# A change to a kernel

A Trainium2 kernel in raw Bass. Each change is traced through the code before it is run; then its result is given, and at the end why.

## The inputs

The reference program's inputs, by name, type and shape:

~~~text
x: float32 [4, 128, 512]
ctx_512: float32 [4, 2048, 256]
L0_xattn_Wq: float32 [512, 512]
L0_xattn_bq: float32 [512]
L0_xattn_Wk: float32 [256, 512]
L0_xattn_bk: float32 [512]
L0_xattn_Wv: float32 [256, 512]
L0_xattn_bv: float32 [512]
L0_attn_D: float32 [512]
L0_attn_Lambda_re: float32 [64]
L0_attn_Lambda_im: float32 [64]
L0_attn_log_dt: float32 [512]
L0_attn_W_re: float32 [512, 64]
L0_attn_W_im: float32 [512, 64]
L0_ffn_w_gate: float32 [512, 8]
L0_ffn_b_gate: float32 [8]
L0_ffn_W1: float32 [8, 512, 2048]
L0_ffn_b1: float32 [8, 2048]
L0_ffn_W2: float32 [8, 2048, 512]
L0_ffn_b2: float32 [8, 512]
~~~

## The kernel

This version passes the check below. Parts that the changes do not touch are left out, as marked.

~~~python
from contextlib import ExitStack
import concourse.bass as bass
from concourse import mybir
F32 = mybir.dt.float32
F32R = mybir.dt.float32r
I32 = mybir.dt.int32
U32 = mybir.dt.uint32
ALU = mybir.AluOpType
ACT = mybir.ActivationFunctionType
AX = mybir.AxisListType.X
P = 128
NB, LQ, D = 4, 128, 512
LK, DC = 2048, 256
NS = 64
NE, DM = 8, 2048
DCH, CCH, MCH = D // P, DC // P, DM // P
KCH = LK // P
NQ = 4
# ... lines 19 to 34 stand in the diff
TABLES = {}
_at = 0
for _name, _n in (("ident", P), ("ones", P), ("cos_f", P), ("sin_f", P), ("cos_t", P), ("sin_t", P),
                  ("pick", P + BL - 1), ("own", HG), ("token", NB), ("earlier", P), ("iota", P), ("blocks", NB), ("rank_e", NE),
                  ("before_e", (NE + 1) * NE)):
# ... lines 40 to 46 stand in the diff
T0, T1, T2, O_BANK = 4, 5, 6, 7
H_BANK, T_BANK, Y_BANK = (4, 5), (6, 7), 0
FILLS = [(S_BANK[d], ("wqk", d)) for d in range(DCH)]
FILLS += [((T0, T1, T2, O_BANK)[b], ("xnT", b)) for b in range(NB)] + [(S_BANK[3], ("bias",))]
# ... lines 51 to 72 left out
def perceiver_layer(nc, x, ctx, ctx_turned, wq_t, wkb_t, bkq, wv, bv, log_dt, w_ri, lam, d_skip,
                    w_gate, b_gate, w1, b1, w2, b2, times, tables, out):
    sorted_rows = nc.dram_tensor("sorted_rows", ((NB + 1) * P, D + 2), F32, kind="Internal").ap()
    with ExitStack() as stack:
        def sb(name, shape, dt=F32):
            return stack.enter_context(nc.sbuf_tensor(name, shape, dt))
        def sem(name):
            return stack.enter_context(nc.semaphore(name))
        bank = stack.enter_context(nc.psum_tensor("bank", [P, 8, 512], F32))
# ... lines 82 to 91 stand in the diff
        hbuf = sb("hbuf", [P, 1024])
        late = sb("late", [P, 5 * D])
        kfreq = late[:, 0:2 * D].rearrange("p (k h) -> p k h", k=2)
        wri = late[:, 2 * D:4 * D].rearrange("p (k h) -> p k h", k=2)
        dt_sb = late[:, 4 * D:5 * D]
        xs_t = late[:].rearrange("p (c n) -> p c n", c=DCH)
        small_at = next_at()
        small = sb("small", [P, 1024])
        tab = sb("tab", [P, TABLE_COLS])
# ... lines 101 to 105 left out
        ident, ones = table("ident"), table("ones")
# ... lines 107 to 131 left out
        def steps_of(first, last):
            return slice(HG * first, HG * last)
        wk_at = 4 * D - DCH * WK
        wk_sb = late[:, wk_at:4 * D].rearrange("p (e c) -> p e c", e=DCH)
        spectra = [[half[:, i * D:(i + 1) * D] for i in range(4)] for half in (work[:, 2048:4096], probs)]
        xn2_t = wri[:, 1, :].rearrange("p (c n) -> p c n", c=DCH)
        wv_sb = hbuf[:].rearrange("p (c n) -> p c n", c=CCH)
        round_v = small[:].rearrange("p (a h) -> p a h", h=D)
        by_group = small[:].rearrange("p (g n) -> p g n", n=2 * HG)
# ... lines 141 to 158 stand in the diff
        _next = [0]
        def col(n):
            _next[0] += n
            assert _next[0] <= COLS
            return cols[:, _next[0] - n:_next[0]]
        lam_c, decay, times_c = col(2), col(1), col(AH + BL + 3)
        step_l, phase_c = times_c[:, 0:AH + BL], times_c[:, AH + BL:]
        step_mag, step_ph = col(AH + BL), step_l
        bn6, mv = col(6), col(2 * NB)
        rstd, var_eps, m_half = col(NB), col(NB), col(NB)
        bkq_sb = col(2 * DCH).rearrange("p (e k) -> p e k", k=2)
        bkq_prod, bkq_sum = col(DCH), col(1)
        qbias, wqb, q_bk = col(3), col(DCH), col(NB)
        row_stats, nbias = col(2 * NB * NQ), col(NB)
        qmax, rsum = row_stats[:, 0:NB * NQ], row_stats[:, NB * NQ:]
# ... lines 174 to 179 stand in the diff
            return tab[:, rt0 + i:rt0 + i + n]
        lmax = route(0, 4)
        lsub = route(4, 32).rearrange("p (b e) -> p b e", e=NE)
# ... lines 183 to 187 left out
        prob = x_ext[:, :, D:D + 1].rearrange("p b o -> p (b o)")
# ... lines 189 to 191 left out
        nwin = tab[:, rt1 + 32:rt1 + 40]
# ... lines 193 to 201 left out
        win_i = icols[:, 0:NE + 1]
        off_i = icols[:, 9:17]
# ... lines 204 to 207 left out
        filled = [sem(f"bank{k}_filled") for k in range(8)]
        drained = [sem(f"bank{k}_drained") for k in range(8)]
        place_loaded = [sem(f"place{k}_loaded") for k in range(NSLOT)]
# ... lines 211 to 218 left out
        b2_loaded = [sem(f"b2_{i}_loaded") for i in range(NB2)]
# ... lines 220 to 232 left out
        xn1_ready, bkq_ready, rmax_ready = sem("xn1_ready"), sem("bkq_ready"), sem("rmax_ready")
        u_ready, xn2_ready = sem("u_ready"), sem("xn2_ready")
        xn2_hi_ready, xn2_lo_ready = sem("xn2_hi_ready"), sem("xn2_lo_ready")
# ... lines 236 to 254 stand in the diff
            b, n = FILL_NO[what]
            eng.wait_ge(filled[b], n)
        def after_read(eng, what):
            b, n = FILL_NO[what]
            eng.wait_ge(drained[b], n)
        def may_fill(eng, what):
            b, n = FILL_NO[what]
            if n > 1:
                eng.wait_ge(drained[b], n - 1)
            return bank[:, b, :]
        def did_fill(ins, what):
            ins.then_inc(filled[FILL_NO[what][0]], 1)
        def may_read(eng, what):
            after_fill(eng, what)
            return bank[:, FILL_NO[what][0], :]
        def did_read(ins, what):
            ins.then_inc(drained[FILL_NO[what][0]], 1)
        def sorted_tokens(eng, c, copy):
# ... lines 273 to 307 stand in the diff
            sp.dma_start(dt_sb, log_dt.partition_broadcast(P)).then_inc(params_loaded, 16)
            sp.dma_start(wk_sb, wkb_t.rearrange("(e p) c -> p e c", p=P)).then_inc(qk_loaded, 16)
            def load_wq(d):
                sp.dma_start(wq_sb[:, :, d * P:(d + 1) * P],
                             wq_t[:, d * P:(d + 1) * P].rearrange("(e p) c -> p e c", p=P)).then_inc(wq_loaded[d], 16)
            def load_x(b):
                sp.dma_start(x_sb[:, b, :], x[b * P:(b + 1) * P, :]).then_inc(x_loaded[b], 16)
# ... lines 315 to 322 left out
            sp.dma_start(tab[:], tables).then_inc(tab_loaded, 16)
            def load_turned(b):
                sp.dma_start(ctx_t[b], ctx_turned[b].rearrange("(c p) n -> p c n", p=P)) \
                    .then_inc(place_loaded[2 * (b % 2)], 16)
            def load_context(b):
                sp.dma_start(ring[:, 2 * (b % 2) + 1, :], ctx[b].rearrange("(p k) c -> p (k c)", p=P)) \
                    .then_inc(place_loaded[2 * (b % 2) + 1], 16)
            load_turned(0)
            load_context(0)
            sp.dma_start(wv_sb, wv.rearrange("(c p) n -> p c n", p=P)).then_inc(wv_loaded, 16)
# ... lines 333 to 335 left out
            sp.dma_start(wri, w_ri.rearrange("k n h -> n k h")).then_inc(wri_loaded, 16)
            sp.dma_start(d_sb, d_skip).then_inc(d_loaded, 16)
            after_fill(sp, ("s", 0, NQ - 1))
            load_turned(2)
            after_fill(sp, ("s", 1, NQ - 1))
            load_turned(3)
            after_fill(sp, ("pv", 0))
            load_context(2)
            after_fill(sp, ("pv", 1))
# ... lines 345 to 351 stand in the diff
                else:
                    src = w2[e].rearrange("(m p) n -> p m n", p=P)[:, (u - 2) * 8:(u - 1) * 8, :]
                    dst = place.rearrange("p (m n) -> p m n", m=8)
# ... lines 355 to 382 stand in the diff
            act.dma_start(lam_c, lam).then_inc(params_loaded, 16)
            act.dma_start(times_c, times).then_inc(params_loaded, 16)
            act.dma_start(bkq_sb, bkq.rearrange("(e p) k -> p e k", p=P)).then_inc(bkq_loaded, 16)
            act.dma_start(wg_sb[:], w_gate.rearrange("(c p) e -> p c e", p=P)).then_inc(gate_loaded, 16)
            act.dma_start(bg_sb[:], b_gate.partition_broadcast(P)).then_inc(gate_loaded, 16)
# ... lines 388 to 401 left out
            def a_sines(i):
                act.wait_ge(a_phase_ready, 2 * i + 2)
                sines = a_tab[:, :, steps_of(max(4 * i, 1), 4 * i + 4)]
                act.activation(sines, sines, ACT.Sin, scale=-TWO_PI).then_inc(a_sin_ready, 1)
            def b_sines(i):
                act.wait_ge(b_turned_ready, 2 * i + 2)
                sines = b_sin1[:, max(4 * i, 1):4 * i + 4, :]
                act.activation(sines, sines, ACT.Sin, scale=-TWO_PI).then_inc(b_sin_ready, 1)
                act.wait_ge(half_ready, 2)
                sines = b_sin2[:, max(4 * i, 1):4 * i + 4, :]
                act.activation(sines, sines, ACT.Sin, scale=-TWO_PI, bias=quarter).then_inc(b_sin_ready, 1)
# ... lines 413 to 436 left out
            def softmax_exp(b, j):
# ... lines 438 to 442 left out
                did_read(act.activation(probs[:, j * 512:(j + 1) * 512], src, ACT.Exp,
                                        bias=nbias[:, b:b + 1], accum_out=rsum[:, NQ * b + j:NQ * b + j + 1]),
# ... lines 445 to 450 left out
            def a_magnitudes(first, last):
                act.wait_ge(step_mag_ready, 1)
                for step in range(first, last):
# ... lines 454 to 457 left out
                    ins = act.activation(a_mags[i][:, :, steps_of(k, k + 1)], heads(dt_sb), ACT.Exp,
                                         scale=step_mag[:, step:step + 1])
# ... lines 460 to 524 left out
            act.activation(pick_r[:], table("pick"), ACT.Identity).then_inc(pick_ready, 1)
# ... lines 526 to 534 left out
            def rows_high(b):
                act.wait_ge(xn2_ready, b + 1)
                act.activation(xn2_hi[b], xn2[:, b, :], ACT.Identity).then_inc(xn2_hi_ready, 1)
# ... lines 538 to 540 left out
            after_fill(act, ("k3", 1))
            act.dma_start(b1_sb, b1).then_inc(bias_loaded, 16)
            act.wait_ge(lsub_ready, 1)
            act.activation(lexp, lsub, ACT.Exp).then_inc(lexp_ready, 1)
            act.wait_ge(windows_ready, 2)
            bounds = [act.value_load(win_i[0:1, e:e + 1], min_val=0, max_val=MAXW) for e in range(2)]
# ... lines 547 to 616 stand in the diff
            def link(ins):
                steps[0] += 1
                ins.then_inc(dve_step, 1)
                dve.wait_ge(dve_step, steps[0])
            dve.memset(m_half, -0.5).then_inc(half_ready, 1)
            dve.memset(quarter, TWO_PI / 4).then_inc(half_ready, 1)
            dve.wait_ge(dt_ready, 2)
            dve.tensor_scalar(step_mag, step_l, decay, -1.0, ALU.mult, ALU.mult).then_inc(step_mag_ready, 1)
            dve.tensor_scalar(step_ph, step_l, lam_c[:, 1:2], 1.0 / TWO_PI, ALU.mult, ALU.mult) \
                .then_inc(step_ph_ready, 1)
            def phases(turns, whole, n, ready):
# ... lines 628 to 631 left out
                dve.tensor_tensor(turns, whole, turns, ALU.subtract).then_inc(ready, 1)
            def a_phases(i):
                first, last = max(2 * i, 1), 2 * i + 2
                phases(a_tab[:, :, steps_of(first, last)], by_group[:, :, steps_of(0, last - first)], i + 1, a_phase_ready)
            def b_phases(i):
                first, last = max(2 * i, 1), 2 * i + 2
                phases(b_sin1[:, first:last, :], round_v[:, 0:last - first, :], AH // 2 + i + 1, b_phase_ready)
            def b_turned(i):
                dve.wait_ge(b_phase_ready, i + 1)
                dve.wait_ge(rows_sent, 32)
                here = b_sin1[:, max(2 * i, 1):2 * i + 2, :]
                dve.scalar_tensor_tensor(out=b_sin2[:, max(2 * i, 1):2 * i + 2, :], in0=here, scalar=-0.25, in1=here,
                                         op0=ALU.is_lt, op1=ALU.add).then_inc(b_turned_ready, 1)
# ... lines 645 to 669 left out
            dve.tensor_reduce(bkq_sum, bkq_prod, AX, ALU.add).then_inc(bkq_ready, 1)
# ... lines 671 to 691 left out
            def row_bias(b):
                link(dve.tensor_reduce(rmax, qmax[:, NQ * b:NQ * b + NQ], AX, ALU.max))
                link(dve.tensor_tensor(rmax_q, rmax, q_bk[:, b:b + 1], ALU.add))
                dve.tensor_tensor(nbias[:, b:b + 1], q_bk[:, b:b + 1], rmax_q, ALU.subtract).then_inc(rmax_ready, 1)
            def a_table(i):
# ... lines 697 to 699 left out
                rows = a_tab[:, :, steps_of(4 * i + first, 4 * i + 4)]
                dve.tensor_tensor(rows, rows, a_mags[i][:, :, steps_of(first, 4)], ALU.mult).then_inc(a_mags_used, 1)
# ... lines 702 to 709 left out
            def b_sum(i):
                rows = fine(i)
                return dve.tensor_tensor(b_sin1[:, rows, :], b_sin1[:, rows, :], b_sin2[:, rows, :], ALU.add)
            def b_table(i):
                rows = fine(i)
# ... lines 715 to 724 left out
                did_read(dve.tensor_tensor(dst, src[:, :, :, two, :], own, ALU.mult), ("k1", f))
# ... lines 726 to 735 left out
                did_read(dve.tensor_copy(k_time, src), ("k2",))
# ... lines 737 to 871 left out
            def rows_low(b):
                dve.wait_ge(xn2_hi_ready, b + 1)
                dve.wait_ge(xn2_ready, b + 1)
                dve.tensor_tensor(xn2_lo[b], xn2[:, b, :], xn2_hi[b], ALU.subtract).then_inc(xn2_lo_ready, 1)
# ... lines 876 to 893 left out
            dve.tensor_tensor(lsub, logits, per_e(lmax), ALU.subtract).then_inc(lsub_ready, 1)
# ... lines 895 to 898 left out
            for b in range(NB):
                link(dve.tensor_tensor(seq_before[:, b + 1, :], seq_before[:, b, :], seq_counts[:, b, :], ALU.add))
            counts = seq_before[:, NB, :]
            did_read(dve.tensor_tensor(slot_e, seq_before[:, 0:NB, :], ranks, ALU.add), ("route",))
# ... lines 903 to 909 stand in the diff
            link(dve.tensor_reduce(slot, slot_e, AX, ALU.add))
            link(dve.tensor_tensor(slot_k, slot.unsqueeze(2).to_broadcast([P, NB, NB]),
                                   table("blocks").unsqueeze(1).to_broadcast([P, NB, NB]), ALU.subtract))
            for b in range(NB):
                dve.tensor_tensor(onehot[:, b, :].rearrange("p (k s) -> p k s", k=NB),
                                  table("iota").unsqueeze(1).to_broadcast([P, NB, P]),
                                  slot_k[:, b, :].unsqueeze(2).to_broadcast([P, NB, P]), ALU.is_equal) \
                    .then_inc(onehot_ready, 1)
            link(dve.tensor_scalar(nwin, nwin, ROUND, None, ALU.add))
            link(dve.tensor_scalar(nwin, nwin, ROUND, None, ALU.subtract))
            link(dve.tensor_tensor(cum_prod, before, nwin.unsqueeze(1).to_broadcast([P, NE + 1, NE]), ALU.mult))
            link(dve.tensor_reduce(cum9, cum_prod, AX, ALU.add))
            dve.tensor_copy(win_i, cum9).then_inc(windows_ready, 1)
# ... lines 923 to 992 stand in the diff
                tiles = slice(0, NB) if k == 1 else slice((k - 2) % NB, (k - 2) % NB + 1)
                pool.wait_ge(var_ready, k)
                pool.tensor_tensor(rstd[:, tiles], var_eps[:, tiles], m_half[:, tiles], ALU.pow) \
# ... lines 996 to 999 left out
            for i in range(2):
                rows = slice(i * P // 2, (i + 1) * P // 2)
                pool.dma_start(sorted_rows[NB * P:, :][rows], pad_rows[rows]).then_inc(rows_sent, 16)
# ... lines 1003 to 1007 left out
            for b in range(NB):
                pool.wait_ge(xn1_ready, b + 1)
                pool.dma_start(x_sb[:, b, :], bv.partition_broadcast(P), accum_op=ALU.add).then_inc(bias_added_to[b], 16)
            for k in range(1, 2 * NB + 1):
                inverse_root(k + 1)
            pool.wait_ge(rows_ready, 2)
            pool.wait_ge(prob_ready, 1)
            for b in range(NB):
                pool.indirect_dma_start(sorted_rows, bass.IndirectOffsetOnAxis(ap=row_i[:, b:b + 1], axis=0),
# ... lines 1017 to 1041 stand in the diff
                return slice(c * P, (c + 1) * P)
            def keep_warm(n, row):
                for _ in range(n):
                    pe.matmul(bank[:, O_BANK, 0:row.shape[1]], row[:, 0:P], row, start=True, stop=True)
# ... lines 1046 to 1085 left out
            def scores(b, j):
                dst = may_fill(pe, ("s", b, j))
                if j == 0:
                    pe.wait_ge(place_loaded[2 * (b % 2)], 16 * (b // 2 + 1))
# ... lines 1090 to 1101 left out
            def probs_context(b, quarters=range(NQ)):
                for j in quarters:
                    if j == 0:
                        may_fill(pe, ("pv", b))
                        pe.wait_ge(place_loaded[2 * (b % 2) + 1], 16 * (b // 2 + 1))
# ... lines 1107 to 1119 left out
            def kernel_in_time():
# ... lines 1121 to 1124 left out
                pe.wait_ge(k_hi_ready, K1 // 2)
                for half in (k_hi, k_lo):
                    if half is k_lo:
                        pe.wait_ge(k_lo_ready, K1 // 2)
# ... lines 1129 to 1234 left out
            def sorting(c, batches):
                for b in batches:
                    dst = may_fill(pe, ("xs", c)) if b == 0 else bank[:, S_BANK[c], :]
                    pe.wait_ge(onehot_ready, b + 1)
                    pe.wait_ge(xn2_lo_ready, b + 1)
                    pe.matmul(dst, xn2_hi[b][:, col_slice(c)], onehot[:, b, :], start=b == 0, stop=False)
                    ins = pe.matmul(dst, xn2_lo[b][:, col_slice(c)], onehot[:, b, :], start=False, stop=b == NB - 1)
                if b == NB - 1:
                    did_fill(ins, ("xs", c))
# ... lines 1244 to 1287 stand in the diff
                pe.wait_ge(drained[b], FILL_COUNT[b])
# ... lines 1289 to 1307 stand in the diff
    def put(name, value):
        lo, hi = TABLES[name]
# ... lines 1310 to 1312 left out
    put("ident", np.eye(P))
# ... lines 1314 to 1370 left out
~~~

## The check

Each version is built for the chip and then run in the instruction-level simulator with its race detector on. The run must end, and the outputs must be finite and agree with the reference within bounds. A version can fail by a data race, a semaphore race, a deadlock, NaN or inf, wrong values, a read of memory that it has not written, or a refusal by the build. The simulator fills memory that was never written with NaN and refuses most reads of bytes that still belong to an earlier tile.

## Change 1, to the kernel above

~~~diff
--- before.py
+++ after.py
@@ -19,16 +19,15 @@
 KPQ = KCH // NQ
 AH, BL = 16, 8
 HG = P // AH
-MAXW = NE + (NB * LQ - NE) // P
-HB_CH = 4
+CT = 4
+TW = P // CT
+MAXW = NE + (NB * LQ - NE) // TW
 NB2 = 2
-NSLOT = 8
-NSPLIT = 4
-BLOCKS = (("h", 0), ("h", 1), ("h", 2), ("o", 0), ("h", 3), ("o", 1), ("o", 2), ("o", 3))
-PARTS = 2 * len(BLOCKS)
-WHOLE = (6, 14, 15)
-HALVED = PARTS - len(WHOLE)
+RING = 10
+NSLOT = RING + 1
 UNITS = 4
+HN = 1024 // CT
+HC = HN // P
 EPS = 1e-5
 ROUND = 1.5 * 2.0 ** 23
 TWO_PI = 6.283185307179586
@@ -40,7 +39,7 @@
     TABLES[_name] = (_at, _at + _n)
     _at += _n
 TABLE_COLS = _at
-COLS = 148
+COLS = 152
 K1 = 16
 WK = DC + 4
 S_BANK = [0, 1, 2, 3]
@@ -82,10 +81,12 @@
         def next_at():
             return -(-nc.sbuf_base // 32) * 32
         ring_at = next_at()
-        ring = sb("ring", [P, NSLOT + 2, 4096])
+        ring = sb("ring", [P, RING, 4096])
         x_ext = sb("x_ext", [P, NB, D + 2])
         x_sb = x_ext[:, :, 0:D]
-        x_rows_w = x_ext[:, 0, :]
+        x_rows_w = x_ext[0:TW, 0, :]
+        y_part = [x_ext[0:TW, k, 0:D] for k in (1, 2)]
+        y_sum = x_ext[0:TW, 3, 0:D]
         work_at = next_at()
         work = sb("work", [P, 4096])
         hbuf_at = next_at()
@@ -141,18 +142,16 @@
         pad_rows = work[:, 0:D + 2]
         k_time = small[:, 0:D]
         b1_sb = small[:, 0:NE * MCH].rearrange("p (e c) -> p e c", e=NE)
-        y_out = small[:, 512:1024]
-        b2_sb = [work[:, i * D:(i + 1) * D] for i in range(NB2)]
-        hid = [work[:, 2048 + i * D:2560 + i * D] for i in range(2)]
-        w_hi = nc.alloc_sbuf_tensor_at("w_hi", [P, NSPLIT, 2, 512], F32R, offset=ring_at + NSLOT * 16384)
-        w_lo = nc.alloc_sbuf_tensor_at("w_lo", [P, NSPLIT, 2, 512], F32R, offset=ring_at + (NSLOT + 1) * 16384)
-        x_hi = nc.alloc_sbuf_tensor_at("x_hi", [P, DCH, P], F32R, offset=work_at + 3072 * 4)
-        x_lo = nc.alloc_sbuf_tensor_at("x_lo", [P, DCH, P], F32R, offset=work_at + 3584 * 4)
+        xw = small[:, NE * MCH:NE * MCH + DCH * TW].rearrange("p (c n) -> p c n", c=DCH)
+        y_out = small[0:TW, 512:1024]
+        b2_sb = [tab[0:TW, P + i * D:P + (i + 1) * D] for i in range(NB2)]
+        hid = [hbuf[:, i * HN:(i + 1) * HN] for i in range(2)]
+        h_t = [hbuf[:, (2 + i) * HN:(3 + i) * HN].rearrange("p (c j n) -> p c j n", c=HC, j=CT) for i in range(2)]
+        w_hi = nc.alloc_sbuf_tensor_at("w_hi", [P, 4, 2, 512], F32R, offset=ring_at + 8 * 16384)
+        w_lo = nc.alloc_sbuf_tensor_at("w_lo", [P, 4, 2, 512], F32R, offset=ring_at + 9 * 16384)
         k_hi = w_hi[:].rearrange("p a b n -> p (a b) n")
         k_lo = nc.alloc_sbuf_tensor_at("k_lo", [P, BL, D], F32R, offset=ring_at + 6 * 16384)
         pick_r = nc.alloc_sbuf_tensor_at("pick_r", [P, P + BL - 1], F32R, offset=small_at + 512 * 4)
-        h_hi = nc.alloc_sbuf_tensor_at("h_hi", [P, 2, HB_CH, P], F32R, offset=hbuf_at)
-        h_lo = nc.alloc_sbuf_tensor_at("h_lo", [P, 2, HB_CH, P], F32R, offset=work_at + 1024 * 4)
         xn2_hi = [w_hi[:, 2 + b // 2, b % 2, :] for b in range(NB)]
         xn2_lo = [w_lo[:, 2 + b // 2, b % 2, :] for b in range(NB)]
         onehot = nc.alloc_sbuf_tensor_at("onehot", [P, NB, D], F32R, offset=work_at)
@@ -174,6 +173,8 @@
         rmax, rmax_q, rtot = col(1), col(1), col(1)
         quarter = col(1)
         spare = row_stats
+        row_cols = col(3)[0:TW]
+        row_prob, row_token, out_token = row_cols[:, 0:1], row_cols[:, 1:2].bitcast(U32), row_cols[:, 2:3].bitcast(U32)
         logits = tab[:, TABLES["pick"][0]:TABLES["pick"][0] + NB * NE].rearrange("p (b e) -> p b e", e=NE)
         rt0 = TABLES["cos_f"][0]
         def route(i, n):
@@ -236,19 +237,20 @@
         hot_ready, lsub_ready, lexp_ready = sem("hot_ready"), sem("lsub_ready"), sem("lexp_ready")
         windows_ready, rows_ready = sem("windows_ready"), sem("rows_ready")
         onehot_ready, pad_ready = sem("onehot_ready"), sem("pad_ready")
-        x_hi_ready, xw_ready = sem("x_hi_ready"), sem("xw_ready")
-        parts_used = sem("parts_used")
-        hi_ready, lo_ready = sem("hi_ready"), sem("lo_ready")
-        h_copied = [sem(f"h{p}_copied") for p in range(2)]
-        t_filled = [sem(f"t{p}_filled") for p in range(2)]
-        h_relu = [sem(f"h{p}_relu") for p in range(2)]
-        h_hi_ready = [sem(f"h{p}_hi_ready") for p in range(2)]
-        h_lo_ready = [sem(f"h{p}_lo_ready") for p in range(2)]
-        y_copied, y_added, rows_sent = sem("y_copied"), sem("y_added"), sem("rows_sent")
+        xw_ready = sem("xw_ready")
+        stages_done = sem("stages_done")
+        h_copied = [sem(f"h{s}_copied") for s in range(2)]
+        t_filled = [sem(f"t{s}_filled") for s in range(2)]
+        h_biased = [sem(f"h{s}_biased") for s in range(2)]
+        h_relu = [sem(f"h{s}_relu") for s in range(2)]
+        y_moved, y_part_ready, y_summed = sem("y_moved"), sem("y_part_ready"), sem("y_summed")
+        y_ready, rows_sent = sem("y_ready"), sem("rows_sent")
         sorted_sent, prob_ready = sem("sorted_sent"), sem("prob_ready")
-        x_rows_loaded, x_rows_ready = sem("x_rows_loaded"), sem("x_rows_ready")
+        x_rows_loaded, x_rows_used = sem("x_rows_loaded"), sem("x_rows_used")
         def weight_place(j):
-            return (0, 2, 1, 3, 4, 5, 7, 6)[j % NSLOT]
+            return (0, 2, 1, 3, 4, 5, 7, 6, 8, 9, 10)[j % NSLOT]
+        def weight_room(j):
+            return ring[:, weight_place(j), :] if weight_place(j) < RING else work[:]
         def weight_count(j):
             return j // NSLOT + (3 if weight_place(j) < NB else 1)
         def after_fill(eng, what):
@@ -273,35 +275,12 @@
             src = may_read(eng, ("xs", c))
             did_read(copy(xs_t[:, c, 0:NB * P], src), ("xs", c))
         def window_row(offset, i):
-            return nc.s_assert_within(offset + i * P, 0, NB * P,
+            return nc.s_assert_within(offset + i * TW, 0, NB * P,
                                       skip_runtime_bounds_check_because="windows cover only the tokens there are")
-        def unit_of(e, n):
-            what, i = BLOCKS[n // 2]
-            return UNITS * e + (0 if what == "h" else 2) + i // 2
-        def weight_part(e, n):
-            what, i = BLOCKS[n // 2]
-            g = n % 2
-            half = ring[:, weight_place(unit_of(e, n)), :]
-            if what == "h":
-                half = half.rearrange("p (d m) -> p d m", d=DCH)
-                return half[:, 2 * g:2 * g + 2, (i % 2) * 512:(i % 2 + 1) * 512]
-            m = HB_CH * (i % 2) + 2 * g
-            return half.rearrange("p (m n) -> p m n", m=8)[:, m:m + 2, :]
-        def wait_block(eng, w, what, i):
-            back = i < 0
-            n = 2 * BLOCKS.index((what, i % 4)) + 2
-            eng.wait_ge(parts_used, PARTS * w + n + (0 if back else PARTS))
-        def halved(n):
-            return n + 1 - len([m for m in WHOLE if m <= n])
-        def block_may_copy(eng, p, w, k):
-            wait_block(eng, w, "h", 2 * k + p)
-            if p == 0 or k == 1:
-                eng.wait_ge(h_lo_ready[p], 2 * w + k + 1 if p == 0 else w + 2)
-            before = 2 * k + p - 2
-            if not {2 * BLOCKS.index(("o", before % 4)) + g for g in range(2)}.isdisjoint(WHOLE):
-                wait_block(eng, w, "o", before)
-        def block_may_relu(eng, p, w, k):
-            eng.wait_ge(t_filled[p], 2 * w + k + 2)
+        def first_layer(e, s):
+            return weight_room(UNITS * e + s).rearrange("p (d m) -> p d m", d=DCH)
+        def second_layer(e, s):
+            return weight_room(UNITS * e + 2 + s).rearrange("p (m n) -> p m n", m=8)
         block = stack.enter_context(nc.Block())
         @block.sync
         def _(sp):
@@ -345,7 +324,7 @@
             load_context(3)
             def load_unit(j):
                 e, u = divmod(j, UNITS)
-                place = ring[:, weight_place(j), :]
+                place = weight_room(j)
                 if u < 2:
                     src = w1[e].rearrange("(d p) m -> p d m", p=P)[:, :, u * 1024:(u + 1) * 1024]
                     dst = place.rearrange("p (d m) -> p d m", d=DCH)
@@ -355,28 +334,29 @@
                 sp.dma_start(dst, src).then_inc(place_loaded[weight_place(j)], 16)
             for j in range(NSLOT):
                 after_fill(sp, (("s", 2, NQ - 1), ("s", 3, NQ - 1), ("pv", 2), ("pv", 3), ("k1", K1 - 1), ("k1", K1 - 1),
-                                ("k1", K1 - 1), ("k2",))[j])
+                                ("k1", K1 - 1), ("k2",), ("xs", DCH - 1), ("xs", DCH - 1),
+                                ("xs", DCH - 1))[j])
                 load_unit(j)
             sp.wait_ge(windows_ready, 1)
+            sp.wait_ge(rows_ready, 2)
+            sp.wait_ge(prob_ready, 1)
             last = [sp.value_load(win_i[0:1, e + 1:e + 2], min_val=0, max_val=MAXW) for e in range(NE)]
             def load_b2(e):
-                sp.dma_start(b2_sb[e % NB2], b2[e].partition_broadcast(P)).then_inc(b2_loaded[e % NB2], 16)
+                sp.dma_start(b2_sb[e % NB2], b2[e].partition_broadcast(TW)).then_inc(b2_loaded[e % NB2], 16)
             def next_b2(e):
-                sp.wait_ge(y_added, last[e] + 1)
+                sp.wait_ge(x_rows_used, last[e] + 1)
                 sp.wait_ge(b2_loaded[e % NB2], 16 * (e // NB2 + 1))
                 load_b2(e + NB2)
-            after_fill(sp, ("xs", DCH - 1))
             for e in range(NB2):
                 load_b2(e)
             for j in range(NSLOT, NE * UNITS):
                 e, u = divmod(j - NSLOT, UNITS)
                 if u == 0 and e > 0:
                     next_b2(e - 1)
-                block = BLOCKS.index(("h" if u < 2 else "o", 2 * (u % 2) + 1))
-                sp.wait_ge(parts_used, PARTS * last[e] + 2 * block + 2)
+                sp.wait_ge(stages_done, UNITS * last[e] + u + 1)
                 sp.wait_ge(place_loaded[weight_place(j)], 16 * (weight_count(j) - 1))
                 load_unit(j)
-            for e in range((NE * UNITS - NSLOT) // UNITS - 1, NE - NB2):
+            for e in range((NE * UNITS - 1 - NSLOT) // UNITS, NE - NB2):
                 next_b2(e)
         @block.scalar
         def _(act):
@@ -547,70 +527,39 @@
             offset = act.value_load(off_i[0:1, 0:1], min_val=0, max_val=NB * P)
             for c in range(0, DCH, 2):
                 sorted_tokens(act, c, lambda dst, src: act.activation(dst, src, ACT.Identity))
-            def split_high(e, w, n):
-                unit = unit_of(e, n)
-                act.wait_ge(place_loaded[weight_place(unit)], 16 * weight_count(unit))
-                act.wait_ge(parts_used, PARTS * (w + 1) + n - NSPLIT + 1)
-                if n == 2:
-                    after_fill(act, ("xs", DCH - 1))
-                act.activation(w_hi[:, n % NSPLIT, :, :], weight_part(e, n), ACT.Identity).then_inc(hi_ready, 1)
-            def outputs_copy(w):
-                act.wait_ge(parts_used, PARTS * w + PARTS)
-                act.wait_ge(rows_sent, 16 * w + 16)
+            def load_rows(first_row, w):
+                act.wait_ge(x_rows_used, w + 1)
                 act.wait_ge(sorted_sent, 16 * NB)
-                act.wait_ge(x_rows_ready, w + 1)
-                act.activation(y_out, bank[:, Y_BANK, :], ACT.Identity, scale=x_rows_w[:, D:D + 1]).then_inc(y_copied, 1)
-            def block_copy(w, k):
-                block_may_copy(act, 0, w, k)
-                act.activation(hid[0], bank[:, H_BANK[0], :], ACT.Identity).then_inc(h_copied[0], 1)
-            def block_relu(e, w, k):
-                block_may_relu(act, 0, w, k)
-                for i in range(HB_CH):
-                    m = 2 * HB_CH * k + i
-                    ins = act.activation(hid[0][:, i * P:(i + 1) * P], bank[:, T_BANK[0], i * P:(i + 1) * P], ACT.Relu,
-                                         bias=b1_sb[:, e, m:m + 1])
-                ins.then_inc(h_relu[0], 1)
-            def block_high(w, i):
-                p, k = i % 2, i // 2
-                act.wait_ge(h_relu[p], 2 * w + k + 2)
-                wait_block(act, w, "o", i - 2 if p == 0 else i - 4)
-                act.activation(h_hi[:, p, :, :], hid[p].rearrange("p (m s) -> p m s", m=HB_CH), ACT.Identity) \
-                    .then_inc(h_hi_ready[p], 1)
+                act.dma_start(x_rows_w, sorted_rows[bass.ds(first_row, TW), :]).then_inc(x_rows_loaded, 16)
+            def outputs_moved(w):
+                act.wait_ge(stages_done, UNITS * w + UNITS)
+                act.wait_ge(sorted_sent, 16 * NB)
+                for k in range(1, CT):
+                    act.wait_ge(y_summed, CT * w + (CT, CT - 1, CT + 2)[k - 1])
+                    act.activation(y_part[(k - 1) % 2], bank[k * TW:(k + 1) * TW, Y_BANK, :], ACT.Identity) \
+                        .then_inc(y_part_ready, 1)
+            def hidden_copied(w, s):
+                act.wait_ge(stages_done, UNITS * w + UNITS + 1 + s)
+                act.activation(hid[s], bank[:, H_BANK[s], 0:HN], ACT.Identity).then_inc(h_copied[s], 1)
             act.wait_ge(bias_loaded, 16)
             act.wait_ge(rows_sent, 32)
+            for c in range(DCH):
+                after_read(act, ("xs", c))
+            act.wait_ge(pad_ready, 1)
             for e in range(NE):
                 if e > 0:
                     bounds.append(act.value_load(win_i[0:1, e + 1:e + 2], min_val=0, max_val=MAXW))
                     offset = act.value_load(off_i[0:1, e:e + 1], min_val=0, max_val=NB * P)
                 with act.If(bounds[e] < bounds[e + 1]):
                     with act.Fori(bounds[e], bounds[e + 1]) as w:
-                        split_high(e, w, 0)
-                        for c in range(DCH):
-                            after_read(act, ("xs", c))
-                        act.wait_ge(pad_ready, 1)
-                        x_win = xs_t[:, :, bass.ds(window_row(offset, w - bounds[e]), P)]
-                        act.activation(x_hi[:], x_win, ACT.Identity).then_inc(x_hi_ready, 1)
-                        for n in range(1, 4):
-                            split_high(e, w, n)
-                        outputs_copy(w)
-                        for n in range(4, 6):
-                            split_high(e, w, n)
-                        block_copy(w, 0)
-                        for n in (7,):
-                            split_high(e, w, n)
-                        block_relu(e, w, 0)
-                        block_high(w, 0)
-                        for n in range(8, 10):
-                            split_high(e, w, n)
-                        block_high(w, 1)
-                        for n in range(10, 12):
-                            split_high(e, w, n)
-                        block_copy(w, 1)
-                        for n in range(12, 14):
-                            split_high(e, w, n)
-                        block_relu(e, w, 1)
-                        block_high(w, 2)
-            outputs_copy(bounds[NE])
+                        first_row = window_row(offset, w - bounds[e])
+                        act.wait_ge(stages_done, UNITS * w + 2)
+                        act.activation(xw, xs_t[:, :, bass.ds(first_row, TW)], ACT.Identity).then_inc(xw_ready, 1)
+                        outputs_moved(w)
+                        load_rows(first_row, w)
+                        hidden_copied(w, 0)
+                        hidden_copied(w, 1)
+            outputs_moved(bounds[NE])
         @block.vector
         def _(dve):
             steps = [0]
@@ -903,7 +852,7 @@
             before = table("before_e").rearrange("p (e f) -> p e f", f=NE)
             link(dve.tensor_tensor(cum_prod, before, counts.unsqueeze(1).to_broadcast([P, NE + 1, NE]), ALU.mult))
             link(dve.tensor_reduce(off9, cum_prod, AX, ALU.add))
-            dve.tensor_scalar(nwin, counts, P / 2 - 0.5, 1.0 / P, ALU.add, ALU.mult)
+            dve.tensor_scalar(nwin, counts, TW / 2 - 0.5, 1.0 / TW, ALU.add, ALU.mult)
             after_read(dve, ("route",))
             link(dve.tensor_tensor(slot_e, slot_e, off9[:, 0:NE].unsqueeze(1).to_broadcast([P, NB, NE]), ALU.add))
             link(dve.tensor_tensor(slot_e, slot_e, hot, ALU.mult))
@@ -923,70 +872,59 @@
             dve.tensor_copy(off_i, off9[:, 0:NE]).then_inc(windows_ready, 1)
             dve.tensor_copy(row_i, slot).then_inc(rows_ready, 1)
             dve.tensor_copy(token, table("token")).then_inc(rows_ready, 1)
-            one_ahead = [*h_copied, *t_filled, *h_relu, *h_lo_ready, y_added, x_rows_ready]
-            for i, s in enumerate(one_ahead + PARTS * [parts_used]):
+            dve.memset(row_cols, 0.0).then_inc(x_rows_used, 1)
+            one_ahead = UNITS * [stages_done] + CT * [y_summed]
+            for i, s in enumerate(one_ahead):
                 dve.memset(spare[:, i:i + 1], 0.0).then_inc(s, 1)
             dve.wait_ge(lexp_ready, 1)
             link(dve.tensor_reduce(psum_e, lexp, AX, ALU.add))
             dve.reciprocal(prob, psum_e).then_inc(prob_ready, 1)
             dve.memset(xs_t[:, :, NB * P:], 0.0).then_inc(pad_ready, 1)
             dve.wait_ge(windows_ready, 2)
-            bounds = [dve.value_load(win_i[0:1, 0:1], min_val=0, max_val=MAXW)]
-            bounds.append(dve.value_load(win_i[0:1, 1:2], min_val=0, max_val=MAXW))
-            offset = dve.value_load(off_i[0:1, 0:1], min_val=0, max_val=NB * P)
+            bounds = [dve.value_load(win_i[0:1, e:e + 1], min_val=0, max_val=MAXW) for e in range(2)]
             for c in range(1, DCH, 2):
                 sorted_tokens(dve, c, dve.tensor_copy)
             dve.wait_ge(bias_loaded, 16)
-            def block_copy(w, k):
-                block_may_copy(dve, 1, w, k)
-                dve.tensor_copy(hid[1], bank[:, H_BANK[1], :]).then_inc(h_copied[1], 1)
-            def block_relu(e, w, k):
-                block_may_relu(dve, 1, w, k)
-                for i in range(HB_CH):
-                    m = HB_CH * (2 * k + 1) + i
-                    ins = dve.tensor_scalar(hid[1][:, i * P:(i + 1) * P], bank[:, T_BANK[1], i * P:(i + 1) * P],
-                                            b1_sb[:, e, m:m + 1], 0.0, ALU.add, ALU.max)
-                ins.then_inc(h_relu[1], 1)
-            def block_low(w, i):
-                p, k = i % 2, i // 2
-                dve.wait_ge(h_hi_ready[p], 2 * w + k + 1 if p == 0 else w + 1)
-                dve.tensor_tensor(h_lo[:, p, :, :], hid[p].rearrange("p (m s) -> p m s", m=HB_CH), h_hi[:, p, :, :],
-                                  ALU.subtract).then_inc(h_lo_ready[p], 1)
-            def low_part(e, w, n):
-                dve.wait_ge(hi_ready, HALVED * w + halved(n))
-                dve.tensor_tensor(w_lo[:, n % NSPLIT, :, :], weight_part(e, n), w_hi[:, n % NSPLIT, :, :],
-                                  ALU.subtract).then_inc(lo_ready, 1)
-            def bias_added(e, w):
+            def hidden_relu(e, w, s):
+                bias = b1_sb[:, e, 8 * s:8 * s + 8].rearrange("p (j c) -> p c j", j=CT).unsqueeze(3)
+                dve.wait_ge(t_filled[s], w + 1)
+                src = bank[:, T_BANK[s], 0:HN].rearrange("p (c j n) -> p c j n", c=HC, j=CT)
+                dve.tensor_tensor(h_t[s], src, bias.to_broadcast([P, HC, CT, TW]), ALU.add).then_inc(h_biased[s], 1)
+                dve.wait_ge(h_biased[s], w + 1)
+                dve.tensor_scalar(h_t[s], h_t[s], 0.0, None, ALU.max).then_inc(h_relu[s], 1)
+            def outputs_summed(w):
+                dve.wait_ge(rows_sent, 16 * w + 16)
+                dve.tensor_copy(out_token, row_token)
+                for k in range(CT):
+                    dve.wait_ge(y_summed, CT * w + CT + k)
+                    if k == 0:
+                        dve.wait_ge(stages_done, UNITS * w + UNITS)
+                        src = bank[0:TW, Y_BANK, :]
+                    else:
+                        dve.wait_ge(y_part_ready, (CT - 1) * w + k)
+                        src = y_part[(k - 1) % 2]
+                    dve.scalar_tensor_tensor(out=y_out if k == CT - 1 else y_sum, in0=src, scalar=row_prob, in1=y_sum,
+                                             op0=ALU.mult, op1=ALU.add).then_inc(y_summed, 1)
+            def rows_biased(e, w):
+                dve.wait_ge(y_summed, CT * w + 2 * CT)
                 dve.wait_ge(x_rows_loaded, 16 * w + 16)
                 dve.wait_ge(b2_loaded[e % NB2], 16 * (e // NB2 + 1))
-                dve.scalar_tensor_tensor(out=x_rows_w[:, 0:D], in0=b2_sb[e % NB2], scalar=x_rows_w[:, D:D + 1],
-                                         in1=x_rows_w[:, 0:D], op0=ALU.mult, op1=ALU.add).then_inc(x_rows_ready, 1)
+                dve.tensor_copy(row_prob, x_rows_w[:, D:D + 1])
+                dve.tensor_copy(row_token, x_rows_w[:, D + 1:D + 2].bitcast(U32))
+                dve.scalar_tensor_tensor(out=y_sum, in0=b2_sb[e % NB2], scalar=x_rows_w[:, D:D + 1],
+                                         in1=x_rows_w[:, 0:D], op0=ALU.mult, op1=ALU.add).then_inc(x_rows_used, 1)
             for e in range(NE):
                 if e > 0:
                     bounds.append(dve.value_load(win_i[0:1, e + 1:e + 2], min_val=0, max_val=MAXW))
-                    offset = dve.value_load(off_i[0:1, e:e + 1], min_val=0, max_val=NB * P)
                 with dve.If(bounds[e] < bounds[e + 1]):
                     with dve.Fori(bounds[e], bounds[e + 1]) as w:
-                        x_win = xs_t[:, :, bass.ds(window_row(offset, w - bounds[e]), P)]
-                        low_part(e, w, 0)
-                        dve.wait_ge(x_hi_ready, w + 1)
-                        dve.tensor_tensor(x_lo[:], x_win, x_hi[:], ALU.subtract).then_inc(xw_ready, 1)
-                        for n in (1, 2, 3, 4, 5, 7):
-                            low_part(e, w, n)
-                        block_copy(w, 0)
-                        block_low(w, 0)
-                        block_relu(e, w, 0)
-                        for n in range(8, 10):
-                            low_part(e, w, n)
-                        block_low(w, 1)
-                        for n in range(10, 12):
-                            low_part(e, w, n)
-                        block_copy(w, 1)
-                        for n in range(12, 14):
-                            low_part(e, w, n)
-                        block_low(w, 2)
-                        block_relu(e, w, 1)
-                        bias_added(e, w)
+                        dve.wait_ge(x_rows_used, w + 1)
+                        outputs_summed(w)
+                        hidden_relu(e, w, 0)
+                        hidden_relu(e, w, 1)
+                        rows_biased(e, w)
+            dve.wait_ge(x_rows_used, bounds[NE] + 1)
+            outputs_summed(bounds[NE])
         @block.gpsimd
         def _(pool):
             def inverse_root(k):
@@ -1017,25 +955,14 @@
                                         x_ext[:, b, :], None).then_inc(sorted_sent, 16)
             pool.wait_ge(sorted_sent, 16 * NB)
             pool.wait_ge(windows_ready, 2)
-            bounds = [pool.value_load(win_i[0:1, 0:1], min_val=0, max_val=MAXW)]
-            for e in range(NE):
-                bounds.append(pool.value_load(win_i[0:1, e + 1:e + 2], min_val=0, max_val=MAXW))
-                offset = pool.value_load(off_i[0:1, e:e + 1], min_val=0, max_val=NB * P)
-                with pool.If(bounds[e] < bounds[e + 1]):
-                    with pool.Fori(bounds[e], bounds[e + 1]) as w:
-                        first_row = window_row(offset, w - bounds[e])
-                        pool.wait_ge(y_copied, w + 1)
-                        pool.wait_ge(rows_sent, 16 * w + 32)
-                        pool.dma_start(x_rows_w, sorted_rows[bass.ds(first_row, P), :]).then_inc(x_rows_loaded, 16)
-                        pool.wait_ge(x_rows_ready, w + 2)
-                        pool.wait_ge(y_copied, w + 2)
-                        pool.tensor_tensor(y_out, y_out, x_rows_w[:, 0:D], ALU.add).then_inc(y_added, 1)
-                        pool.wait_ge(y_added, w + 2)
-                        pool.tensor_tensor(rstd, m_half, m_half, ALU.mult)
-                        pool.indirect_dma_start(out, bass.IndirectOffsetOnAxis(ap=x_rows_w[:, D + 1:D + 2].bitcast(U32), axis=0),
-                                                y_out, None, bounds_check=NB * LQ - 1, oob_is_err=False) \
-                            .then_inc(rows_sent, 16)
-            pool.wait_ge(rows_sent, 16 * bounds[NE] + 32)
+            windows = pool.value_load(win_i[0:1, NE:NE + 1], min_val=0, max_val=MAXW)
+            with pool.Fori(0, windows) as w:
+                pool.wait_ge(y_summed, CT * w + 3 * CT)
+                pool.wait_ge(rows_sent, 16 * w + 32)
+                pool.tensor_tensor(rstd, m_half, m_half, ALU.mult)
+                pool.indirect_dma_start(out, bass.IndirectOffsetOnAxis(ap=out_token, axis=0), y_out, None,
+                                        bounds_check=NB * LQ - 1, oob_is_err=False).then_inc(rows_sent, 16)
+            pool.wait_ge(rows_sent, 16 * windows + 32)
         @block.tensor
         def _(pe):
             def col_slice(c):
@@ -1244,44 +1171,38 @@
             for batches in (range(0, 2), range(2, NB)):
                 for c in range(DCH):
                     sorting(c, batches)
-            def products(e, w, what, i, dst, rows, start, stop, low_rows, high_rows):
-                for g in range(2):
-                    n = 2 * BLOCKS.index((what, i)) + g
-                    if n in WHOLE:
-                        unit = unit_of(e, n)
+            def hidden(e, w, s, chunks):
+                unit = UNITS * e + s
+                for d in chunks:
+                    if d == 0:
                         pe.wait_ge(place_loaded[weight_place(unit)], 16 * weight_count(unit))
-                        terms = [(hid[i % 2][:, col_slice(2 * g + c)], weight_part(e, n)[:, c, :]) for c in range(2)]
-                    else:
-                        high_rows()
-                        pe.wait_ge(hi_ready, HALVED * w + halved(n))
-                        terms = [(rows(x, 2 * g + c), part[:, n % NSPLIT, c, :])
-                                 for x, part in ((0, w_hi), (1, w_hi), (0, w_lo)) for c in range(2)]
-                    for q, (kept, moved) in enumerate(terms):
-                        if n not in WHOLE and q == 2:
-                            low_rows()
-                        if n not in WHOLE and q == 4:
-                            pe.wait_ge(lo_ready, HALVED * w + halved(n))
-                        ins = pe.matmul(dst, kept, moved,
-                                        start=start and g == 0 and q == 0, stop=stop and g == 1 and q == len(terms) - 1)
-                    ins.then_inc(parts_used, 1)
-            def hidden(e, w, i):
-                p, k = i % 2, i // 2
-                pe.wait_ge(h_copied[p], 2 * w + k + 1)
-                products(e, w, "h", i, bank[:, H_BANK[p], :], lambda x, d: (x_hi, x_lo)[x][:, d, :], True, True,
-                         lambda: pe.wait_ge(xw_ready, w + 1), lambda: pe.wait_ge(x_hi_ready, w + 1))
-            def turn_hidden(w, i):
-                p, k = i % 2, i // 2
-                pe.wait_ge(h_copied[p], 2 * w + k + 2)
-                pe.wait_ge(h_relu[p], 2 * w + k + 1)
-                for c in range(HB_CH):
-                    ins = pe.transpose(bank[:, T_BANK[p], col_slice(c)], hid[p][:, col_slice(c)], ident)
-                ins.then_inc(t_filled[p], 1)
-            def output(e, w, i):
-                p, k = i % 2, i // 2
-                low = 2 * w + k + 2 if p == 0 else w + 2
-                pe.wait_ge(h_relu[p], 2 * w + k + 2)
-                products(e, w, "o", i, bank[:, Y_BANK, :], lambda x, c: (h_hi, h_lo)[x][:, p, c, :], i == 0, i == 3,
-                         lambda: pe.wait_ge(h_lo_ready[p], low), lambda: pe.wait_ge(h_hi_ready[p], low - 1))
+                        if s == 0:
+                            pe.wait_ge(xw_ready, w + 1)
+                    for j in range(CT):
+                        ins = pe.matmul(bank[j * TW:(j + 1) * TW, H_BANK[s], 0:HN], xw[:, d, :],
+                                        first_layer(e, s)[:, d, j * HN:(j + 1) * HN], start=d == 0, stop=d == DCH - 1)
+                if d == DCH - 1:
+                    ins.then_inc(stages_done, 1)
+            def turn_hidden(w, s):
+                pe.wait_ge(h_copied[s], w + 1)
+                for c in range(HC):
+                    ins = pe.transpose(bank[:, T_BANK[s], col_slice(c)], hid[s][:, col_slice(c)], ident)
+                ins.then_inc(t_filled[s], 1)
+            def output(e, w, s, chunks):
+                unit = UNITS * e + 2 + s
+                for c in chunks:
+                    if c == 0:
+                        pe.wait_ge(place_loaded[weight_place(unit)], 16 * weight_count(unit))
+                        pe.wait_ge(h_relu[s], w + 1)
+                        if s == 0:
+                            pe.wait_ge(y_summed, CT * w + CT + 1)
+                            pe.wait_ge(y_part_ready, (CT - 1) * w + CT - 1)
+                    for j in range(CT):
+                        ins = pe.matmul(bank[j * TW:(j + 1) * TW, Y_BANK, :], h_t[s][:, c, j, :],
+                                        second_layer(e, s)[:, HC * j + c, :],
+                                        start=s == 0 and c == 0, stop=s == 1 and c == HC - 1)
+                if c == HC - 1:
+                    ins.then_inc(stages_done, 1)
             pe.wait_ge(windows_ready, 2)
             bounds = [pe.value_load(win_i[0:1, e:e + 1], min_val=0, max_val=MAXW) for e in range(NE + 1)]
             for b in range(8):
@@ -1289,19 +1210,14 @@
             for e in range(NE):
                 with pe.If(bounds[e] < bounds[e + 1]):
                     with pe.Fori(bounds[e], bounds[e + 1]) as w:
-                        hidden(e, w, 0)
-                        hidden(e, w, 1)
+                        hidden(e, w, 0, (0, 1, 2, 3))
+                        hidden(e, w, 1, (0, 1))
                         turn_hidden(w, 0)
-                        hidden(e, w, 2)
+                        hidden(e, w, 1, (2, 3))
+                        output(e, w, 0, (0,))
                         turn_hidden(w, 1)
-                        pe.wait_ge(y_copied, w + 1)
-                        output(e, w, 0)
-                        hidden(e, w, 3)
-                        turn_hidden(w, 2)
-                        output(e, w, 1)
-                        turn_hidden(w, 3)
-                        output(e, w, 2)
-                        output(e, w, 3)
+                        output(e, w, 0, (1,))
+                        output(e, w, 1, (0, 1))
 def shape_tables():
     import numpy as np
     t = np.zeros((P, TABLE_COLS), np.float32)
~~~

### Trace

1. The hunks in order.
 - Constants: windows shrink to TW = 32 rows with CT = 4, MAXW follows, RING = 10, NSLOT = 11.
 - COLS goes from 148 to 152.
 - `ring` keeps ten places; `y_part` and `y_sum` become views of `x_ext[0:TW, 1..3, 0:D]`.
 - `b2_sb` moves into `tab`, `xw` into `small`, `hid` and `h_t` into `hbuf`; the high/low split tiles of the expert layers go.
 - `row_cols` is new.
 - Semaphores: `stages_done`, `h_biased`, `y_part_ready`, `y_summed` and `x_rows_used` replace the split counters; `weight_room` sends place 10 to `work`.
 - SP loads units by `stages_done`. ACT moves partial outputs and loads rows. DVE sums, biases and applies relu. Pool scatters, and no longer loads rows or adds them. PE computes four 32-column tiles per bank.
 - `nwin` uses TW.

2. Space and names. `ring` was `NSLOT + 2` = 10 places and is RING = 10. The columns printed add up to 30+24+14+12+8+5+11+32+4+3+1 = 144, and `col(3)` makes 147 of 152. `cols` grows by 16 bytes and nothing else printed grows. Eleven semaphores go and eight plus three `place_loaded` come, so the count holds.

3. Unit loads. Places 0 to 10 are loaded first. Places 8, 9 and 10 wait for the fill `("xs", DCH - 1)`, after the last matmul that reads `onehot`, `xn2_hi` and `xn2_lo`. For j = 11, `divmod(0, 4)` names unit 0, which held the same place 0. SP waits `UNITS*last[e] + u + 1`. DVE memsets give 4 and each window gives 4, so stage u of window last-1 brings 4(last-1)+5+u, the same number. An empty expert 0 asks for at most 4, met by the memsets, and the `place_loaded` wait covers the earlier load. The last trip, j = 31, names unit 20 (e = 5, u = 0). The trailing loop runs `next_b2(5)`, loading bias 7, so all eight biases come.

4. `b2_sb` takes tab columns 128 to 1151, over the tables from `ones` to part of `iota`. SP waits `rows_ready` 2 (token table read), `prob_ready` 1 (`psum_e` and `lexp` done), and before that the xs fill, which follows `onehot_ready`. `ident` at 0 to 127 stays, and the transposes still need it. Where `icols` lies is in a left-out line, so nothing is claimed of it.

5. Hidden path. `xw` is rewritten after `stages_done` 4w+2, the count after hidden(1) of window w-1: at w = 0 the memsets pass it, at w = 3 it is 14. PE waits `xw_ready` w+1. `H_BANK` is refilled only after `turn_hidden` of the previous window waited `h_copied`. `T_BANK` is refilled after `output` waited `h_relu`. `h_t` at window w is written after outputs_summed(w) waited 4w+4. PE writes 32-partition outputs at j*32, and each start flag clears its own quadrant only, by the Trainium skill's page on PSUM, so four groups in one bank coexist.

6. Output path in steady state. A round of DVE sums gives four counts on `y_summed`, starting at 4. ACT waits 4w+4, 4w+3 and 4w+6 for k = 1, 2, 3. `y_part[0]` was last read at k = 3 of the prior round (count 4w+4), `y_part[1]` at k = 2 (4w+3), and `y_part[0]` again after k = 1 of this round (4w+6). All three agree. PE waits 4w+5 and 3w+3 before rewriting `Y_BANK`. Pool at w waits 4w+12, the end of outputs_summed(w+1). `out_token` is overwritten after `rows_sent` 16w+16, which means the send of window w-2 is done. No cycle appears: DVE at w needs ACT's moved parts, which need window w-1's PE stages, `sorted_sent` and DVE's earlier sums; the part for k = 3 also needs DVE's sum at k = 1 of this round, and of ACT's parts of this round that sum needs only the first.

7. The first trip, w = 0, is special, because outputs_summed runs before any window's output exists. DVE passes `x_rows_used` 1 (own memset), `rows_sent` 16 (pad rows gave 32), `y_summed` 4 and `stages_done` 4 (own memsets). It then issues, at k = 0, `out=y_sum, in0=bank[0:TW, Y_BANK, :], scalar=row_prob, in1=y_sum`. `row_prob` is 0 by memset and `bank` 0 holds finite xs values, so the stored numbers equal the old ones and no NaN comes. It is still a write of `x_ext[0:32, 3, 0:512]`.

8. Who else uses those bytes then? Pool does: `pool.indirect_dma_start(sorted_rows, ... x_ext[:, b, :], None).then_inc(sorted_sent, 16)` for b = 3 reads the same rows. It starts after `rows_ready` 2 and `prob_ready` 1, and completes at `sorted_sent`. Does DVE wait on that? Its waits between `prob_ready` and the sum are `windows_ready` 2, the fills of xs 1 and 3, `bias_loaded` 16, then those of step 7. The xs fills come from PE, which waits for `onehot_ready` and `xn2_lo_ready`. `bias_loaded` is an ACT DMA of `b1`. None of them follows `sorted_sent`.

9. Does ACT carry the order across? `outputs_moved` has `act.wait_ge(sorted_sent, 16 * NB)`, and `y_part_ready` would pass it on, but DVE waits for `y_part_ready` only under `else`, at k = 1. The k = 0 write has already been issued. The removed `bias_added` waited `x_rows_loaded`, which pool raised only after `sorted_sent`; that wait went and only ACT's copy replaces it. So the read by the b = 3 DMA and the write at k = 0 are unordered. That the values match does not order them.

10. A second place at the same instruction: DVE reads bank 0, partitions 0 to 31, while ACT's `sorted_tokens(act, 0, ...)` may still be reading bank 0. ACT itself waits `after_read` of every xs, and DVE waits for no drain of xs 0. The Trainium skill says that ScalarE and VectorE reads of one bank and quadrant collide, reads included. ACT's later reads of quadrants 1 to 3 beside DVE's quadrant 0 are in different quadrants and close.

11. Weighing. The steady-state counters agree, loads and tables are guarded, and the operands start at legal partitions. The fault met first is the k = 0 sum of window 0, which writes `y_sum` over `x_ext` without any wait that follows `sorted_sent`; the unordered bank 0 read is a lesser companion. Since the values do not change, wrong numbers are not expected. The forecast is a data race reported on `x_ext` between the DVE sum and the pool's scatter source.

Verdict before the run: it fails with a data race (chance of passing: 10 in 100).

### Result

The version failed with a data race.

~~~text
PsumBankConflict: PSUM bank conflict (core 0): DVE READ(bank) and the earlier Activation READ(bank) both use PSUM bank 0, partitions 0-31, and nothing orders them: the earlier instruction is Activation instruction #126 and engine DVE is only synchronized with Activation instructions through #125.
Prior Instruction I-612 : ACT Activation wait:S[bank0_filled]>=13 out=[dt.float32@late_set:[[2560, 128], [1, 512]]] in=[dt.float32@bank_set:[[4096, 128], [1, 512]], 0, 1, 0] func=ActivationFunctionType.Identity  update:S[bank0_drained]++1
Current Instruction I-1755 : DVE TensorScalarPtr wait:S[stages_done]>=R[DVE_tmp_1751] out=[dt.float32@x_ext_set+1542:[[2056, 32], [1, 512]]] in=[dt.float32@bank_set:[[4096, 32], [1, 512]], dt.float32@cols_set+144:[[152, 32], [1, 1]], dt.float32@x_ext_set+1542:[[2056, 32], [1, 512]]] op0=AluOpType.mult reverse0=False op1=AluOpType.add reverse1=False apply_transpose=False is_tensor_scalar_addr=False is_scalar_tensor_tensor=True is_tensor_tensor_scan=False negate_second_output=False  update:S[y_summed]++1
~~~

## Why change 1 failed

Another version passed the same check. Against the failing version:

~~~diff
--- before.py
+++ after.py
@@ -243,8 +243,8 @@
         t_filled = [sem(f"t{s}_filled") for s in range(2)]
         h_biased = [sem(f"h{s}_biased") for s in range(2)]
         h_relu = [sem(f"h{s}_relu") for s in range(2)]
-        y_moved, y_part_ready, y_summed = sem("y_moved"), sem("y_part_ready"), sem("y_summed")
-        y_ready, rows_sent = sem("y_ready"), sem("rows_sent")
+        y_part_ready, y_summed = sem("y_part_ready"), sem("y_summed")
+        send_turn, rows_sent = sem("send_turn"), sem("rows_sent")
         sorted_sent, prob_ready = sem("sorted_sent"), sem("prob_ready")
         x_rows_loaded, x_rows_used = sem("x_rows_loaded"), sem("x_rows_used")
         def weight_place(j):
@@ -885,6 +885,7 @@
             for c in range(1, DCH, 2):
                 sorted_tokens(dve, c, dve.tensor_copy)
             dve.wait_ge(bias_loaded, 16)
+            after_read(dve, ("xs", 0))
             def hidden_relu(e, w, s):
                 bias = b1_sb[:, e, 8 * s:8 * s + 8].rearrange("p (j c) -> p c j", j=CT).unsqueeze(3)
                 dve.wait_ge(t_filled[s], w + 1)
@@ -898,6 +899,7 @@
                 for k in range(CT):
                     dve.wait_ge(y_summed, CT * w + CT + k)
                     if k == 0:
+                        dve.wait_ge(sorted_sent, 16 * NB)
                         dve.wait_ge(stages_done, UNITS * w + UNITS)
                         src = bank[0:TW, Y_BANK, :]
                     else:
@@ -956,10 +958,12 @@
             pool.wait_ge(sorted_sent, 16 * NB)
             pool.wait_ge(windows_ready, 2)
             windows = pool.value_load(win_i[0:1, NE:NE + 1], min_val=0, max_val=MAXW)
+            pool.tensor_tensor(rstd, m_half, m_half, ALU.mult).then_inc(send_turn, 1)
             with pool.Fori(0, windows) as w:
                 pool.wait_ge(y_summed, CT * w + 3 * CT)
                 pool.wait_ge(rows_sent, 16 * w + 32)
-                pool.tensor_tensor(rstd, m_half, m_half, ALU.mult)
+                pool.wait_ge(send_turn, w + 1)
+                pool.tensor_tensor(rstd, m_half, m_half, ALU.mult).then_inc(send_turn, 1)
                 pool.indirect_dma_start(out, bass.IndirectOffsetOnAxis(ap=out_token, axis=0), y_out, None,
                                         bounds_check=NB * LQ - 1, oob_is_err=False).then_inc(rows_sent, 16)
             pool.wait_ge(rows_sent, 16 * windows + 32)
~~~

The message names the DVE sum at k = 0 of the first `outputs_summed`, which reads `bank[0:TW, Y_BANK, :]` (bank 0, partitions 0-31), and the Activation copy of `sorted_tokens(act, 0, ...)`, which reads all 128 partitions of bank 0 (I-612, `bank0_filled` >= 13).

Before window 0 no output exists, so DVE's gate `stages_done` >= `UNITS * 0 + UNITS` = 4 is met by DVE's own four memsets. Its other waits after `prob_ready` are its own counts, `rows_sent`, the fills of xs 1 and 3, and `bias_loaded`, whose DMA ACT issues before its copies. None follows I-612. ACT's waits for the drains of xs bind ACT alone, and DVE waits `y_part_ready` only from k = 1.

In the earlier kernel ACT itself read `Y_BANK` in `outputs_copy`, after its own copies; the move to DVE lost that.

`after_read(dve, ("xs", 0))` waits for I-612's own `drained` increment, so it cures the fault. The Trainium skill decides the case: two engines on one bank and quadrant at once collide, reads against reads included, with error 1004 and wrong data. A chip is exposed whenever the two overlap: `row_prob` is 0, but ACT's copied tokens can be spoiled. Whether they overlap in time is not run.

The trace in hindsight. The forecast was right. Its main cause was wrong: step 11 predicted a race "on `x_ext` between the DVE sum and the pool's scatter source", while the message reports bank 0, DVE against Activation. Step 10 holds the real cause, and "a lesser companion" in step 11 is false, since that pair is what the check reported.

Step 9 is false in "that wait went": `rows_biased` keeps `dve.wait_ge(x_rows_loaded, 16 * w + 16)`, but it is issued after the sum.

The second fault, the k = 0 write over rows Pool still sends, stands in the failing code by its printed waits; no run reported it. The passing version adds `dve.wait_ge(sorted_sent, 16 * NB)` and does not have it. Step 4 left `icols` open on left-out lines, and the failing run does not settle that, though the passing version keeps `b2_sb` and `icols` unchanged.

To carry over. When a read of a PSUM bank moves to another engine and its first trip is gated by seeded counts, check that this engine waits for the drain of the bank's earlier use, even when both accesses only read.
